# A change to a kernel

A Trainium2 kernel in Tile for eight cores. Each change is traced through the code before it is run; then its result is given, and at the end why.

## The inputs

From the reference program:

~~~python
kernel_name = 'mk_flamingo_gated_d1_seqx_r8_33a254'
~~~

The reference program's inputs, by name, type and shape, before any split over the cores:

~~~text
x: bfloat16 [16, 128, 256]
ctx_2048: bfloat16 [16, 128, 256]
g_xattn: bfloat16 [1]
g_ffn: bfloat16 [1]
L0_xattn_ssm_kernel: bfloat16 [16, 256]
L0_xattn_D: bfloat16 [16]
L0_ffn_Wg: bfloat16 [256, 8]
L0_ffn_W1: bfloat16 [8, 256, 352]
L0_ffn_W3: bfloat16 [8, 256, 352]
L0_ffn_W2: bfloat16 [8, 352, 256]
L0_ffn_sw1: bfloat16 [256, 352]
L0_ffn_sw3: bfloat16 [256, 352]
L0_ffn_sw2: bfloat16 [352, 256]
~~~

## The kernel

This version passes the check below.

~~~python
import numpy as np
import ml_dtypes
from concourse import mybir, bass
G = [list(range(8))]
BF = mybir.dt.bfloat16
HF = mybir.dt.float16
F32 = mybir.dt.float32
F32R = mybir.dt.float32r
U16 = mybir.dt.uint16
U32 = mybir.dt.uint32
ALU = mybir.AluOpType
ACT = mybir.ActivationFunctionType
AX = mybir.AxisListType
ET = mybir.EngineType
EPS = 1e-5
EIGHT = ("core_a", "core_b", "hbm")
def input_shard_spec():
    return {
        "x": (None, EIGHT, None),
        "ctx_2048": (None, EIGHT, None),
        "L0_xattn_ssm_kernel": (EIGHT, None),
        "L0_xattn_D": (EIGHT,),
        "L0_ffn_W1": (EIGHT, None, None),
        "L0_ffn_W3": (EIGHT, None, None),
        "L0_ffn_W2": (EIGHT, None, None),
    }
def kernel(tc, ins, outs):
    nc = tc.nc
    out = outs[0]
    X, C = ins["x"], ins["ctx_2048"]
    V, A, P, T, S = nc.vector, nc.scalar, nc.gpsimd, nc.tensor, nc.sync
    p = np.arange(128)
    b_, j_ = p // 8, p % 8
    before = (b_[:, None] < b_[None, :]).astype(np.float32)
    same = (b_[:, None] == b_[None, :]).astype(np.float32)
    within = same * (j_[:, None] < j_[None, :])
    bfc = np.concatenate([before, same, within - same], 1)
    iok = np.broadcast_to(np.repeat(np.arange(1, 257), 16)[None, :], (128, 4096))
    slot_base = np.broadcast_to((256.0 * np.arange(8) + 1)[None, :, None], (128, 8, 2)).reshape(128, 16)
    reset = np.ones((128, 8, 16), np.float32)
    reset[:, :, 0] = 0
    iotap = 128.0 * np.arange(16)[None, :] + p[:, None] + 1.0
    f32c = np.concatenate([iotap, slot_base, reset.reshape(128, 128)], 1).astype(np.float32)
    c_bf = nc.inline_tensor(bfc.astype(ml_dtypes.bfloat16), name="c_bf")
    c_iok = nc.inline_tensor(iok[0:1].astype(np.float16), name="c_iok")
    c_f = nc.inline_tensor(f32c, name="c_f")
    with (
        tc.sbuf_pool(name="sb", bufs=1) as sb,
        tc.sbuf_pool(name="zp", bufs=4) as zp,
        tc.sbuf_pool(name="slp", bufs=8) as slp,
        tc.psum_pool(name="pst", bufs=2) as pst,
        tc.manual_schedule(engines={ET.PE, ET.DVE, ET.Activation, ET.Pool, ET.SP}),
    ):
        psy_cm = tc.psum_pool(name="psy", bufs=3)
        psy = psy_cm.__enter__()
        def tile(shape, dt, name):
            return sb.tile(shape, dt, name=name)
        kpad = tile([1, 384], BF, "kpad")
        cc_t = tile([128, 2, 256], BF, "cc_t")
        xx_t = tile([128, 2, 256], BF, "xx_t")
        D_bf = tile([128, 2], BF, "D_bf")
        g_bf = tile([128, 2], BF, "g_bf")
        toep = tile([128, 2, 256], BF, "toep")
        K = ins["L0_xattn_ssm_kernel"]
        onesf = tile([128, 128], F32, "onesf")
        warm = tile([128, 512], BF, "warm")
        V.memset(warm[:], 1.0)
        V.memset(kpad[:, 0:128], 0.0)
        k1 = K[1:2, :]
        S.dma_start(out=toep[:, 1, :], in_=bass.AP(k1.tensor, k1.offset - 127, [[1, 128], [1, 256]]))
        S.dma_start(out=xx_t[:, 1, :], in_=X[:, 8:16, :])
        S.dma_start(out=cc_t[:, 1, :], in_=C[:, 8:16, :])
        S.dma_start(out=kpad[:, 128:384], in_=K[0:1, :])
        S.dma_start(out=D_bf[:], in_=ins["L0_xattn_D"][:].unsqueeze(0).broadcast_to([128, 2]))
        S.dma_start(out=g_bf[:, 0:1], in_=ins["g_xattn"][:].unsqueeze(0).broadcast_to([128, 1]))
        S.dma_start(out=cc_t[:, 0, :], in_=C[:, 0:8, :])
        S.dma_start(out=xx_t[:, 0, :], in_=X[:, 0:8, :])
        pre = tile([1, 8], F32, "pre")
        V.memset(onesf[:], 1.0)
        A.activation(pre[:], onesf[0:1, 0:8], ACT.Exp)
        kb = kpad[:, 128:384]
        S.dma_start(out=toep[:, 0, :], in_=bass.AP(kb.tensor, kb.offset - 127, [list(kb.ap[0]), [1, 128], [1, 256]]))
        S.dma_start(out=g_bf[:, 1:2], in_=ins["g_ffn"][:].unsqueeze(0).broadcast_to([128, 1]))
        wg = tile([128, 2, 8], BF, "wg")
        S.dma_start(out=wg[:], in_=ins["L0_ffn_Wg"].rearrange("(c p) e -> p c e", p=128))
        cbf = tile([128, 384], BF, "cbf")
        S.dma_start(out=cbf[:], in_=c_bf[:, :])
        bef, sam, wms = cbf[:, 0:128], cbf[:, 128:256], cbf[:, 256:384]
        cf = tile([128, 160], F32, "cf")
        S.dma_start(out=cf[:], in_=c_f[:, :])
        iotap_t, slotb, rst = cf[:, 0:16], cf[:, 16:32].rearrange("p (e h) -> p e h", e=8), cf[:, 32:160]
        def wload(w1, w3, w2, nm):
            a = tile([128, 2, 352], BF, nm + "1")
            b = tile([128, 2, 352], BF, nm + "3")
            c = tile([128, 3, 256], BF, nm + "2")
            S.dma_start(out=a[:], in_=w1.rearrange("(c p) f -> p c f", p=128))
            S.dma_start(out=b[:], in_=w3.rearrange("(c p) f -> p c f", p=128))
            S.dma_start(out=c[:, 0:2, :], in_=w2[0:256, :].rearrange("(c p) f -> p c f", p=128))
            S.dma_start(out=c[0:96, 2, :], in_=w2[256:352, :])
            return a, b, c
        sw = wload(ins["L0_ffn_sw1"][:, :], ins["L0_ffn_sw3"][:, :], ins["L0_ffn_sw2"][:, :], "s")
        iok_t = tile([128, 256, 16], HF, "iok_t")
        S.dma_start(out=iok_t[:].rearrange("p s k -> p (s k)"), in_=c_iok[0:1, :].broadcast_to([128, 4096]))
        ew = wload(ins["L0_ffn_W1"][0], ins["L0_ffn_W3"][0], ins["L0_ffn_W2"][0], "e")
        xn = tile([128, 2, 256], BF, "xn")
        xn_all = tile([128, 8, 2, 256], BF, "xn_all")
        msk = tile([128, 2, 8], BF, "msk")
        msk_all = tile([128, 8, 2, 8], BF, "msk_all")
        oe = tile([128, 2, 256], BF, "oe")
        oe_all = [tile([128, 8, 128], BF, f"oe_all{i}") for i in range(4)]
        fin = [tile([128, n], BF, f"fin{i}") for i, n in enumerate((128, 128, 128, 128))]
        fin_all = [tile([128, 8, 256], BF, f"fin_all{h}") for h in range(2)]
        I_bf = tile([128, 128], BF, "I_bf")
        I_f = tile([128, 128], F32, "I_f")
        J_bf = tile([128, 128], BF, "J_bf")
        up = tile([128, 128], BF, "up")
        mhalf = tile([128, 2], F32, "mhalf")
        i8 = tile([128, 8], U32, "i8")
        ctr = tile([128, 2, 128], BF, "ctr")
        ones_h = tile([128, 128], HF, "ones_h")
        def select(t, pattern, base, mult, op, init, fill):
            V.memset(t[:], init)
            P.affine_select(out=t[:], in_=t[:], pattern=pattern, base=base, channel_multiplier=mult, compare_op=op, fill=fill)
        select(I_bf, [[-1, 128]], 0, 1, ALU.not_equal, 0.0, 1.0)
        select(up, [[1, 128]], -127, 1, ALU.is_ge, 1.0, 0.0)
        select(J_bf, [[1, 128]], -127, 1, ALU.not_equal, 0.0, 1.0)
        select(I_f, [[-1, 128]], 0, 1, ALU.not_equal, 0.0, 1.0)
        P.memset(mhalf[:], -0.5)
        P.iota(i8[:], pattern=[[1, 8]], base=0, channel_multiplier=0)
        P.memset(ctr[:], -1.0 / 256)
        P.affine_select(out=ctr[:, 0, :], in_=ctr[:, 0, :], pattern=[[-1, 128]], base=0, channel_multiplier=1,
                        compare_op=ALU.not_equal, fill=255.0 / 256)
        P.memset(ones_h[:], 1.0)
        pid = V.partition_id()
        dump = [None]
        def heat(n, cols=256):
            for _ in range(n):
                T.matmul(dump[0][:, 0:cols], warm[:, 0:128], warm[:, 0:cols], start=True, stop=True)
        def new_dump(pool, tag):
            dump[0] = pool.tile([128, 512], F32, name="dump", tag=tag)
        new_dump(psy, "y")
        H = (1, 0)
        cx = [tile([128, 2, 16, 12], BF, f"cx{h}") for h in range(2)]
        ch = [tile([128, 2, 16, 8], BF, f"ch{h}") for h in range(2)]
        cl = [tile([128, 2, 16, 8], BF, f"cl{h}") for h in range(2)]
        qx = [tile([128, 2, 16, 16], F32, f"qx{h}") for h in range(2)]
        def c_transposes(h):
            pt = pst.tile([128, 2, 128], BF, name="pt", tag="pt")
            for lc in range(2):
                T.transpose(pt[:, lc, :], cc_t[:, h, lc * 128:lc * 128 + 128], I_bf[:])
            s = pt[:].rearrange("p c (b j) -> p (c b) j", j=8)
            d = cx[h][:].rearrange("p c b k -> p (c b) k")
            A.copy(d[:, :, 4:12], s)
            A.copy(d[:, :, 0:4], s[:, :, 4:8])
        def c_split(h):
            c = cx[h][:].rearrange("p c b k -> p (c b) k")[:, :, 4:12]
            f = lambda t: t[:].rearrange("p c b j -> p (c b) j")
            V.tensor_scalar(out=f(ch[h]).bitcast(U16), in0=c.bitcast(U16), scalar1=0xFFF0, scalar2=None, op0=ALU.bitwise_and)
            V.tensor_tensor(out=f(cl[h]), in0=c, in1=f(ch[h]), op=ALU.subtract)
        kvt = [[[tile([128, 784], F32R, f"kv{h}{lc}{u}") for u in range(2)] for lc in range(2)] for h in range(2)]
        def kv(engs, h, lc, u):
            c = cx[h][:, lc]
            o = kvt[h][lc][u]
            c4 = c[:, :, 4:12]
            s = (ch if u == 0 else cl)[h][:, lc]
            def win(off, step, n):
                return bass.AP(c4.tensor, c4.offset + off, [list(c4.ap[0]), [step, n], [12, 16], [1, 8]])
            if engs[0]:
                engs[0].tensor_tensor(out=o[:, 0:256].rearrange("p (s b i) -> p s b i", s=2, b=16), in0=win(0, -4, 2),
                                      in1=s.unsqueeze(1).broadcast_to([128, 2, 16, 8]), op=ALU.mult)
            if engs[1]:
                engs[1].tensor_tensor(out=o[:, 256:784].rearrange("p (d b i) -> p d b i", d=3, b=16)[:, :, :, 0:8], in0=win(-1, -1, 3),
                                      in1=s.unsqueeze(1).broadcast_to([128, 3, 16, 8]), op=ALU.mult)
        def dup(h, lc, u):
            o = kvt[h][lc][u][:, 256:784].rearrange("p (g i) -> p g i", i=11)
            A.copy(o[:, :, 8:11], o[:, :, 0:3])
        tt = tile([128, 2, 256], F32R, "tt")
        tl = tile([128, 2, 128], F32R, "tl")
        tm = tile([128, 2, 128], BF, "tm")
        DI = tile([128, 2, 128], BF, "DI")
        tg = tile([128, 2], F32, "tg")
        qs = tile([128, 2, 6], F32, "qs")
        qmv = tile([128, 2, 2], F32, "qmv")
        qve = tile([128, 2], F32, "qve")
        qrs = tile([128, 2], F32, "qrs")
        qn = tile([128, 2, 256], F32, "qn")
        def toep_mask(h):
            V.tensor_tensor(out=tm[:, h, :], in0=toep[:, h, 0:128], in1=up[:], op=ALU.mult)
        def toep_mm(h, tp, part):
            if part == 0:
                T.matmul(tp[:, 128:256], J_bf[:], toep[:, h, 128:256], start=True, stop=True)
                T.matmul(tp[:, 0:128], J_bf[:], tm[:, h, :], start=True, stop=False)
            else:
                T.matmul(tp[:, 0:128], I_bf[:], DI[:, h, :], start=False, stop=True)
                A.copy(tt[:, h, :], tp[:])
        def toep_lo(h, tp):
            V.tensor_tensor(out=tl[:, h, :], in0=tp[:, 0:128], in1=tt[:, h, 0:128].bitcast(F32), op=ALU.subtract)
        def qstats(h):
            V.bn_aggr(qmv[:, h, :], qs[:, h, :])
            V.tensor_scalar(out=qve[:, h:h + 1], in0=qmv[:, h, 1:2], scalar1=EPS, scalar2=None, op0=ALU.add)
            P.tensor_tensor(out=qrs[:, h:h + 1], in0=qve[:, h:h + 1], in1=mhalf[:, 0:1], op=ALU.pow)
        def qnorm(h):
            V.tensor_scalar(out=qrs[:, h:h + 1], in0=qrs[:, h:h + 1], scalar1=tg[:, 0:1], scalar2=None, op0=ALU.mult)
            V.tensor_scalar(out=qn[:, h, :], in0=xx_t[:, h, :], scalar1=qmv[:, h, 0:1], scalar2=qrs[:, h:h + 1], op0=ALU.subtract, op1=ALU.mult)
        def q_transposes(h):
            pt = pst.tile([128, 2, 128], F32, name="ptq", tag="pt")
            for lc in range(2):
                T.transpose(pt[:, lc, :], qn[:, h, lc * 128:lc * 128 + 128], I_f[:])
            d = qx[h][:].rearrange("p c b k -> p (c b) k")
            s = pt[:].rearrange("p c (b j) -> p (c b) j", j=8)
            A.copy(d[:, :, 4:12], s)
            d0, s4 = d[:, :, 0:4], s[:, :, 4:8]
            A.copy(bass.AP(d0.tensor, d0.offset, [list(d0.ap[0]), [16, 32], [12, 2], [1, 4]]),
                   bass.AP(s4.tensor, s4.offset, [list(s4.ap[0]), [8, 32], [-4, 2], [1, 4]]))
        def conv_passes(h, lc):
            m, s, l = tt[:, h, 0:128], tt[:, h, 128:256], tl[:, h, :]
            if lc == 0:
                return [(m, kvt[h][0][0]), (l, kvt[h][0][0]), (m, kvt[h][0][1])]
            return [(s, kvt[h][0][0]), (s, kvt[h][0][1]), (m, kvt[h][1][0]), (l, kvt[h][1][0]), (m, kvt[h][1][1])]
        def conv_tile():
            return psy.tile([128, 4, 256], F32, name="y", tag="y")
        def conv_pass(y, w, k, first, last):
            T.matmul(y[:].rearrange("p s k -> p (s k)")[:, 0:432], w, k[:, 0:432], start=first, stop=last)
            T.matmul(y[:, 2:4, 0:176], w, k[:, 432:784].rearrange("p (d i) -> p d i", d=2), start=first, stop=last)
        def conv(h, lc):
            y = conv_tile()
            ps = conv_passes(h, lc)
            for n, (w, k) in enumerate(ps):
                conv_pass(y, w, k, n == 0, n == len(ps) - 1)
            return y
        def z_tile():
            return zp.tile([128, 9, 128], F32, name="z", tag="z")
        def z_mults(h, lc, z, y, *between):
            q = qx[h][:, lc]
            q0 = q[:, :, 4:12]
            def qv(off, step, n):
                return bass.AP(q0.tensor, q0.offset + off, [list(q0.ap[0]), [step, n], [16, 16], [1, 8]])
            zz = lambda a, b: z[:, a:b].rearrange("p s (b j) -> p s b j", j=8)
            V.tensor_tensor(out=zz(0, 2), in0=y[:, 0, :].rearrange("p (s b j) -> p s b j", s=2, b=16), in1=qv(0, -4, 2), op=ALU.mult)
            if between:
                between[0]()
            y1 = y[:, 1, 0:176]
            def yv(off, step):
                return bass.AP(y1.tensor, y1.offset + off, [list(y1.ap[0]), [step, 3], [11, 16], [1, 8]])
            V.tensor_tensor(out=zz(2, 5), in0=yv(0, 256), in1=qv(-1, -1, 3), op=ALU.mult)
            for f in between[1:]:
                f()
            V.tensor_tensor(out=zz(5, 8), in0=yv(1, 257), in1=qv(1, 1, 3), op=ALU.mult)
        def conv_part(y, w, k, part, first, last):
            if part == 0:
                T.matmul(y[:, 0:432], w, k[:, 0:432], start=first, stop=last)
            else:
                T.matmul(y[:], w, k[:, 432:784].rearrange("p (d i) -> p d i", d=2), start=first, stop=last)
        def z_mults_parts(h, lc, z, ya, yb, *between):
            q0 = qx[h][:, lc][:, :, 4:12]
            def qv(off, step):
                return bass.AP(q0.tensor, q0.offset + off, [list(q0.ap[0]), [step, 2], [16, 16], [1, 8]])
            def zz(a, step):
                t = z[:, a, :]
                return bass.AP(t.tensor, t.offset, [list(t.ap[0]), [step * 128, 2], [8, 16], [1, 8]])
            def yv(t, off, step):
                return bass.AP(t.tensor, t.offset + off, [list(t.ap[0]), [step, 2], [11, 16], [1, 8]])
            a1, b2 = ya[:, 256:432], yb[:, 0, :]
            V.tensor_tensor(out=zz(0, 1), in0=ya[:, 0:256].rearrange("p (s b j) -> p s b j", s=2, b=16), in1=qv(0, -4), op=ALU.mult)
            V.tensor_tensor(out=zz(2, 3), in0=yv(a1, 0, 1), in1=qv(-1, 2), op=ALU.mult)
            for f in between:
                f()
            V.tensor_tensor(out=zz(3, 1), in0=yv(b2, 0, 176), in1=qv(-2, -1), op=ALU.mult)
            V.tensor_tensor(out=zz(6, 1), in0=yv(b2, 2, 177), in1=qv(2, 1), op=ALU.mult)
        def z_fold(z):
            P.tensor_tensor(out=z[:, 2:5], in0=z[:, 2:5], in1=z[:, 5:8], op=ALU.add)
            P.tensor_tensor(out=z[:, 0:2], in0=z[:, 0:2], in1=z[:, 2:4], op=ALU.add)
        def z_sum(h, lc, z, o, slots=range(8)):
            T.matmul(o, I_bf[:], xx_t[:, h, lc * 128:lc * 128 + 128], start=True, stop=False)
            for i in slots:
                T.matmul(o, z[:, i, :], I_f[:], is_transpose=True, start=False, stop=(i == slots[-1]))
        x1 = tile([128, 2, 256], F32, "x1")
        x1T = tile([128, 2, 128], F32, "x1T")
        xs = tile([128, 2, 2, 6], F32, "xs")
        mv = tile([128, 2, 2], F32, "mv")
        rs = tile([128, 2], F32, "rs")
        lg = tile([128, 2, 8], F32, "lg")
        lmax = tile([128, 2, 8], F32, "lmax")
        idx = tile([128, 2, 8], U32, "idx")
        nm = tile([128, 2], F32, "nm")
        ex = tile([128, 2, 8], F32, "ex")
        se = tile([128, 2], F32, "se")
        gate = tile([128, 2], F32, "gate")
        wgc = tile([128, 2, 8], F32, "wgc")
        def x_transposes(h, dst):
            pt = pst.tile([128, 2, 128], BF, name="ptx", tag="pt")
            for lc in range(2):
                T.transpose(pt[:, lc, :], xx_t[:, h, lc * 128:lc * 128 + 128], I_bf[:])
            for lc in range(2):
                A.copy(dst[lc], pt[:, lc, :])
        def centred_router(pw):
            for o in range(2):
                for i in range(2):
                    T.matmul(pw[:, o, :], ctr[:, 0 if i == o else 1, :], wg[:, i, :], start=(i == 0), stop=(i == 1))
        def logit_mm(h, lc, pl):
            T.matmul(pl[:], x1T[:, lc, :], wgc[:, lc, :], start=(lc == 0), stop=(lc == 1))
        def x1_transpose(h, lc):
            pt = pst.tile([128, 128], F32, name="ptx1", tag="pt")
            T.transpose(pt[:], x1[:, h, lc * 128:lc * 128 + 128], I_f[:])
            A.copy(x1T[:, lc, :], pt[:])
        def row_rs(h):
            P.tensor_tensor(out=rs[:, h:h + 1], in0=mv[:, h, 1:2], in1=mhalf[:, 0:1], op=ALU.pow)
        def add_eps(h):
            V.tensor_scalar(out=mv[:, h, 1:2], in0=mv[:, h, 1:2], scalar1=EPS, scalar2=None, op0=ALU.add)
        def gate_exp(h):
            A.activation(ex[:, h, :], lg[:, h, :], ACT.Exp, bias=nm[:, h:h + 1], scale=rs[:, h:h + 1], accum_out=se[:, h:h + 1])
        fin_outs = [fin_all[0][:], fin_all[1][:]]
        with tc.collective(replica_groups=G, shared_outs=[xn_all[:], msk_all[:], *[t[:] for t in oe_all]] + fin_outs, sems=9) as cc:
            def gather(dst, src, sem):
                cc.remote_dma_broadcast_einops(dst, src, remote_sem=cc.sems[sem], repeat="R p f -> S p R f")
            tp1 = pst.tile([128, 256], F32, name="tp", tag="pt")
            heat(9)
            toep_mask(1)
            V.bn_stats(qs[:, 1, :], xx_t[:, 1, :])
            qstats(1)
            toep_mm(1, tp1, 0)
            heat(2)
            c_transposes(1)
            c_split(1)
            P.tensor_tensor(out=DI[:], in0=I_bf[:].unsqueeze(1).broadcast_to([128, 2, 128]), in1=D_bf[:].unsqueeze(2).broadcast_to([128, 2, 128]), op=ALU.mult)
            A.activation(tg[:, 0:1], g_bf[:, 0:1], ACT.Tanh)
            kv((P, P), 1, 0, 1)
            heat(7)
            toep_mm(1, tp1, 1)
            kv((V, V), 1, 0, 0)
            qnorm(1)
            dup(1, 0, 0)
            heat(3)
            y10 = conv_tile()
            (p0, p1, p2) = conv_passes(1, 0)
            c_transposes(0)
            conv_pass(y10, *p0, True, False)
            dup(1, 0, 1)
            q_transposes(1)
            toep_lo(1, tp1)
            kv((V, V), 1, 1, 0)
            kv((P, P), 1, 1, 1)
            conv_pass(y10, *p1, False, False)
            conv_pass(y10, *p2, False, True)
            dup(1, 1, 0)
            c_split(0)
            toep_mask(0)
            tp0 = pst.tile([128, 256], F32, name="tp", tag="pt")
            y11 = conv_tile()
            ps11 = conv_passes(1, 1)
            conv_pass(y11, *ps11[0], True, False)
            conv_pass(y11, *ps11[1], False, False)
            toep_mm(0, tp0, 0)
            dup(1, 1, 1)
            toep_mm(0, tp0, 1)
            conv_pass(y11, *ps11[2], False, False)
            conv_pass(y11, *ps11[3], False, False)
            conv_pass(y11, *ps11[4], False, True)
            kv((P, P), 0, 0, 1)
            z10, z11, z00, z01 = (z_tile() for _ in range(4))
            def q0_stats():
                V.bn_stats(qs[:, 0, :], xx_t[:, 0, :])
            z_mults(1, 0, z10, y10, q0_stats, lambda: V.bn_aggr(qmv[:, 0, :], qs[:, 0, :]))
            V.tensor_scalar(out=qve[:, 0:1], in0=qmv[:, 0, 1:2], scalar1=EPS, scalar2=None, op0=ALU.add)
            kv((V, V), 0, 0, 0)
            P.tensor_tensor(out=qrs[:, 0:1], in0=qve[:, 0:1], in1=mhalf[:, 0:1], op=ALU.pow)
            dup(0, 0, 1)
            px10 = pst.tile([128, 144], F32, name="px10", tag="pt")
            z_sum(1, 0, z10, px10[:, 0:128])
            pw = px10[:, 128:144].rearrange("p (o e) -> p o e", o=2)
            centred_router(pw)
            dup(0, 0, 0)
            A.copy(x1[:, 1, 0:128], px10[:, 0:128])
            A.copy(wgc[:], pw)
            kv((P, P), 0, 1, 0)
            kv((None, P), 0, 1, 1)
            V.tensor_scalar(out=qrs[:, 0:1], in0=qrs[:, 0:1], scalar1=tg[:, 0:1], scalar2=None, op0=ALU.mult)
            V.tensor_scalar(out=qn[:, 0, :], in0=xx_t[:, 0, :], scalar1=qmv[:, 0, 0:1], scalar2=qrs[:, 0:1], op0=ALU.subtract, op1=ALU.mult)
            toep_lo(0, tp0)
            y00 = conv_tile()
            ps00 = conv_passes(0, 0)
            conv_pass(y00, *ps00[0], True, False)
            q_transposes(0)
            conv_pass(y00, *ps00[2], False, False)
            dup(0, 1, 0)
            conv_pass(y00, *ps00[1], False, True)
            z_mults(1, 1, z11, y11)
            kv((V, None), 0, 1, 1)
            y01 = [psy.tile(sh, F32, name=f"y01{i}", tag="y") for i, sh in enumerate(([128, 432], [128, 2, 176]))]
            ps01 = conv_passes(0, 1)
            dup(0, 1, 1)
            x_transposes(0, [z00[:, 8, :], z01[:, 8, :]])
            for i in range(4):
                conv_part(y01[0], *ps01[i], 0, i == 0, False)
            A.activation(tg[:, 1:2], g_bf[:, 1:2], ACT.Tanh)
            conv_part(y01[0], *ps01[4], 0, False, True)
            for i in range(5):
                conv_part(y01[1], *ps01[i], 1, i == 0, i == 4)
            z_fold(z11)
            z_mults(0, 0, z00, y00)
            P.tensor_tensor(out=z00[:, 0:4], in0=z00[:, 0:4], in1=z00[:, 4:8], op=ALU.add)
            P.tensor_tensor(out=z00[:, 0:2], in0=z00[:, 0:2], in1=z00[:, 2:4], op=ALU.add)
            P.tensor_tensor(out=z00[:, 0], in0=z00[:, 0], in1=z00[:, 1], op=ALU.add)
            z_mults_parts(0, 1, z01, *y01, lambda: V.bn_stats(xs[:, 1, 0, :], x1[:, 1, 0:128]))
            x1_transpose(1, 0)
            px11 = pst.tile([128, 128], F32, name="px11", tag="pt")
            z_sum(1, 1, z11, px11[:], (0, 1, 4))
            A.copy(x1[:, 1, 128:256], px11[:])
            zr = tile([128, 128], F32, "zr")
            V.tensor_reduce(out=zr[:], in_=z01[:, 2:9].rearrange("p s k -> p k s"), axis=AX.X, op=ALU.add)
            pl0 = psy.tile([128, 8], F32, name="pl0", tag="y")
            parts = [(z00[:, 8], 0), (z01[:, 0], 1), (z01[:, 1], 1), (z00[:, 0], 0), (zr[:], 1)]
            def logit_part(i):
                u, lc = parts[i]
                T.matmul(pl0[:], u, wgc[:, lc, :], start=(i == 0), stop=(i == 4))
            logit_part(0)
            logit_part(1)
            x1_transpose(1, 1)
            pl1 = pst.tile([128, 8], F32, name="pl", tag="pt")
            logit_part(2)
            logit_mm(1, 0, pl1)
            logit_mm(1, 1, pl1)
            logit_part(3)
            logit_part(4)
            pxy = [psy.tile([128, 128], F32, name=f"pxy{i}", tag="y") for i in range(2)]
            z_sum(0, 0, z00, pxy[0][:], (0,))
            for i, u in enumerate((z01[:, 0], z01[:, 1], zr[:])):
                T.matmul(pxy[1][:], u, I_f[:], is_transpose=True, start=(i == 0), stop=(i == 2))
            for lc in range(2):
                A.copy(x1[:, 0, lc * 128:lc * 128 + 128], pxy[lc][:])
            V.bn_stats(xs[:, 1, 1, :], x1[:, 1, 128:256])
            V.bn_aggr(mv[:, 1, :], xs[:, 1])
            V.max(lmax[:, 1, :], pl1[:])
            add_eps(1)
            V.max_index(idx[:, 1, :], lmax[:, 1, :], pl1[:])
            V.tensor_tensor(out=msk[:, 1, :], in0=i8[:], in1=idx[:, 1, 0:1].broadcast_to([128, 8]), op=ALU.is_equal)
            V.max(lmax[:, 0, :], pl0[:])
            V.max_index(idx[:, 0, :], lmax[:, 0, :], pl0[:])
            V.tensor_tensor(out=msk[:, 0, :], in0=i8[:], in1=idx[:, 0, 0:1].broadcast_to([128, 8]), op=ALU.is_equal)
            A.copy(lg[:, 1, :], pl1[:])
            row_rs(1)
            gather(msk_all[:].rearrange("p c h e -> p c (h e)"), msk[:].rearrange("p h e -> p (h e)"), 0)
            def x_norm(h):
                V.tensor_scalar(out=xn[:, h, :], in0=x1[:, h, :], scalar1=mv[:, h, 0:1], scalar2=rs[:, h:h + 1], op0=ALU.subtract, op1=ALU.mult)
            x_norm(1)
            for lc in range(2):
                V.bn_stats(xs[:, 0, lc, :], pxy[lc][:])
            V.bn_aggr(mv[:, 0, :], xs[:, 0])
            gather(xn_all[:, :, 1, :], xn[:, 1, :], 1)
            cc.wait_inc(cc.sems[0], 16, acquire=[msk_all[:]])
            mo = tile([128, 16], BF, "mo")
            sc16 = tile([128, 16], BF, "sc16")
            posm = tile([128, 16], HF, "posm")
            Pk = tile([128, 256, 16], BF, "Pk")
            mt = tile([128, 8, 16], BF, "mt")
            scan = tile([128, 8, 16], BF, "scan")
            V.tensor_copy(mo[:], msk_all[:].rearrange("p c h e -> p (c h) e")[:, :, bass.ds(pid, 1)].rearrange("p k o -> p (k o)"))
            add_eps(0)
            row_rs(0)
            nmr = tile([128, 1], F32, "nmr")
            P.tensor_scalar(out=nmr[:], in0=mv[:, 0, 0:1], scalar1=rs[:, 0:1], scalar2=-1.0, op0=ALU.mult, op1=ALU.mult)
            for h in H:
                P.tensor_scalar(out=nm[:, h:h + 1], in0=lmax[:, h, 0:1], scalar1=rs[:, h:h + 1], scalar2=-1.0, op0=ALU.mult, op1=ALU.mult)
            V.tensor_tensor_scan(out=sc16[:], data0=onesf[:, 0:16], data1=mo[:], initial=0.0, op0=ALU.mult, op1=ALU.add)
            xnT = tile([128, 2, 256], BF, "xnT")
            def own_transposes(h):
                pt = pst.tile([128, 2, 128], BF, name="ptn", tag="pt")
                for dc in range(2):
                    T.transpose(pt[:, dc, :], xn[:, h, dc * 128:dc * 128 + 128], I_bf[:])
                A.copy(xnT[:, :, h * 128:h * 128 + 128], pt[:])
            new_dump(pst, "pt")
            heat(4, 128)
            own_transposes(1)
            A.copy(lg[:, 0, :], pl0[:])
            A.activation(xn[:, 0, :], x1[:, 0, :], ACT.Identity, bias=nmr[:], scale=rs[:, 0:1])
            gather(xn_all[:, :, 0, :], xn[:, 0, :], 2)
            cc.wait_inc(cc.sems[1], 16, acquire=[xn_all[:, :, 1, :]])
            cc.wait_inc(cc.sems[2], 16, acquire=[xn_all[:, :, 0, :]])
            heat(6, 128)
            def hidden_mm(w, rhs, f, n0, n, ph):
                m = 128 if f < 2 else 96
                for u in range(2):
                    for dc in range(2):
                        T.matmul(ph[0:m, u, :], w[u][:, dc, f * 128:f * 128 + m], rhs[:, dc, n0:n0 + n], start=(dc == 0), stop=(dc == 1))
            def hidden_act(f, n, ph):
                m = 128 if f < 2 else 96
                sl = slp.tile([128, 256], F32, name="sl", tag="sl")
                A.activation(sl[0:m, 0:n], ph[0:m, 0, :], ACT.Silu)
                return sl
            def hidden_mul(hT, f, n0, n, ph, sl):
                m = 128 if f < 2 else 96
                V.tensor_tensor(out=hT[0:m, f, n0:n0 + n], in0=ph[0:m, 1, :], in1=sl[0:m, 0:n], op=ALU.mult)
            def ffn_out(w, hT, po, t, a=0, b=256):
                for f in range(3):
                    m = 128 if f < 2 else 96
                    T.matmul(po[:], hT[0:m, f, t * 128:t * 128 + 128], w[2][0:m, f, a:b], start=(f == 0), stop=(f == 2))
            psy_cm.__exit__(None, None, None)
            psf_cm = tc.psum_pool(name="psf", bufs=6)
            psf = psf_cm.__enter__()
            shT = tile([128, 3, 256], BF, "shT")
            def shared_hidden(h, f0, nf):
                ph = psf.tile([128, nf, 2, 128], F32, name=f"ph{h}{f0}", tag="y")
                for f in range(nf):
                    hidden_mm(sw, xnT, f0 + f, h * 128, 128, ph[:, f])
                return ph
            def shared_act(h, f0, nf, ph):
                m = 128 if f0 < 2 else 96
                sl = slp.tile([128, 2, 128], F32, name="sl", tag="sl")
                A.activation(sl[0:m, 0:nf, :], ph[0:m, :, 0, :], ACT.Silu)
                return sl
            def shared_mul(h, f0, nf, ph, sl):
                m = 128 if f0 < 2 else 96
                V.tensor_tensor(out=shT[0:m, f0:f0 + nf, h * 128:h * 128 + 128], in0=ph[0:m, :, 1, :], in1=sl[0:m, 0:nf, :], op=ALU.mult)
            pm16 = dump[0][:, 256:272]
            T.matmul(pm16, wms, mo[:], start=True, stop=False)
            T.matmul(pm16, bef, sc16[:, 15:16].broadcast_to([128, 16]), start=False, stop=False)
            T.matmul(pm16, sam, sc16[:], start=False, stop=True)
            sh1 = [(1, f0, nf, shared_hidden(1, f0, nf)) for f0, nf in ((0, 2), (2, 1))]
            V.scalar_tensor_tensor(out=posm[:].rearrange("p (h c) -> p c h", h=2), in0=pm16.rearrange("p (c h) -> p c h", h=2), scalar=1.0,
                                   in1=mo[:].rearrange("p (c h) -> p c h", h=2), op0=ALU.add, op1=ALU.mult)
            def onehots(s, h):
                V.tensor_tensor(out=Pk[:, s * 128:s * 128 + 128, h * 8:h * 8 + 8], in0=posm[:, h * 8:h * 8 + 8].unsqueeze(1).broadcast_to([128, 128, 8]),
                                in1=iok_t[:, s * 128:s * 128 + 128, h * 8:h * 8 + 8], op=ALU.is_equal)
            onehots(0, 1)
            onehots(1, 1)
            V.tensor_copy(mt[:], msk_all[:].rearrange("p c h e -> p e (c h)"))
            onehots(0, 0)
            gate_exp(1)
            gate_exp(0)
            A.activation(pre[:], onesf[0:1, 0:8], ACT.Silu)
            V.tensor_tensor_scan(out=scan[:].rearrange("p e k -> p (e k)"), data0=rst, data1=mt[:].rearrange("p e k -> p (e k)"),
                                 initial=0.0, op0=ALU.mult, op1=ALU.add)
            onehots(1, 0)
            sl1 = [shared_act(*u) for u in sh1]
            shared_mul(*sh1[0], sl1[0])
            xdT = tile([128, 2, 256], BF, "xdT")
            ehT = tile([128, 3, 256], BF, "ehT")
            order = [(c, h) for h in H for c in range(8)]
            def dispatch(s, pd, ks):
                for n in ks:
                    c, h = order[n]
                    for dc in range(2):
                        T.matmul(pd[dc], xn_all[:, c, h, dc * 128:dc * 128 + 128], Pk[:, s * 128:s * 128 + 128, h * 8 + c], start=(n == 0), stop=(n == 15))
            def evac(s, pd):
                for dc in range(2):
                    A.copy(xdT[:, dc, s * 128:s * 128 + 128], pd[dc])
            pd = [[psf.tile([128, 128], F32, name=f"pd{s}{dc}", tag="y") for dc in range(2)] for s in range(2)]
            pd = [[t[:] for t in u] for u in pd]
            dispatch(0, pd[0], range(8))
            dispatch(1, pd[1], range(8))
            own_transposes(0)
            pp = pst.tile([128, 8, 16], F32, name="pp", tag="pt")
            T.matmul(pp[:], wms, mt[:], start=True, stop=False)
            T.matmul(pp[:], bef, scan[:, :, 15:16].broadcast_to([128, 8, 16]), start=False, stop=False)
            T.matmul(pp[:], sam, scan[:], start=False, stop=True)
            own_m = mt[:].rearrange("p e (c h) -> p e c h", h=2)[:, :, bass.ds(pid, 1), :]
            own_p = pp[:].rearrange("p e (c h) -> p e c h", h=2)[:, :, bass.ds(pid, 1), :]
            own = tile([128, 8, 2], F32, "own")
            keep = tile([128, 8, 2], F32, "keep")
            V.tensor_tensor(out=own[:], in0=own_p, in1=slotb, op=ALU.add)
            V.scalar_tensor_tensor(out=keep[:], in0=own_p, scalar=256.0, in1=own_m, op0=ALU.is_lt, op1=ALU.mult)
            V.reciprocal(gate[:], se[:])
            V.tensor_tensor(out=own[:], in0=own[:], in1=keep[:], op=ALU.mult)
            shared_mul(*sh1[1], sl1[1])
            sid = tile([128, 2], F32, "sid")
            V.tensor_reduce(out=sid[:], in_=own[:].rearrange("p e h -> p h e"), axis=AX.X, op=ALU.add)
            V.tensor_scalar(out=gate[:], in0=gate[:], scalar1=tg[:, 1:2], scalar2=None, op0=ALU.mult)
            dg = tile([128, 2, 128], HF, "dg")
            for h in range(2):
                V.tensor_scalar(out=dg[:, h, :], in0=I_bf[:], scalar1=sid[:, h:h + 1], scalar2=None, op0=ALU.mult)
            dispatch(0, pd[0], range(8, 16))
            evac(0, pd[0])
            dispatch(1, pd[1], range(8, 13))
            ps_ = pst.tile([128, 256], F32, name="ps_", tag="pt")
            sl_bc = tile([128, 256], HF, "sl_bc")
            Q = tile([128, 16, 256], BF, "Q")
            half = [[2 * e + s for e in range(8)] for s in range(2)]
            def make_q(ks, eng=V):
                for k in ks:
                    eng.tensor_scalar(out=Q[:, k, :], in0=sl_bc[:], scalar1=iotap_t[:, k:k + 1], scalar2=None, op0=ALU.is_equal)
            def expert_hidden(s):
                phs = [psf.tile([128, 2, 128], F32, name=f"pe{f}", tag="y") for f in range(3)]
                sl = []
                for f in range(3):
                    hidden_mm(ew, xdT, f, s * 128, 128, phs[f])
                    sl.append(hidden_act(f, 128, phs[f]))
                return phs, sl
            def expert_mul(s, phs, sl):
                for f in range(3):
                    hidden_mul(ehT, f, s * 128, 128, phs[f], sl[f])
            oe_sems = (3, 4, 7, 8)
            def expert_out(s, i):
                pe = pst.tile([128, 128], F32, name=f"pe{s}{i}", tag="pt")
                ffn_out(ew, ehT, pe, s, i * 128, i * 128 + 128)
                A.copy(oe[:, s, i * 128:i * 128 + 128], pe[:])
                gather(oe_all[2 * s + i][:], oe[:, s, i * 128:i * 128 + 128], oe_sems[2 * s + i])
            T.matmul(ps_[:], ones_h[:], dg[:].rearrange("p h t -> p (h t)"), start=True, stop=True)
            A.copy(sl_bc[:], ps_[:])
            e0 = expert_hidden(0)
            dispatch(1, pd[1], range(13, 16))
            evac(1, pd[1])
            make_q(half[0][0:1])
            make_q(half[0][6:8], P)
            expert_mul(0, *e0)
            sh0 = [(0, 0, 2, shared_hidden(0, 0, 2))]
            sl0 = shared_act(*sh0[0])
            expert_out(0, 0)
            make_q(half[1][7:8], P)
            make_q(half[0][1:5])
            shared_mul(*sh0[0], sl0)
            e1 = expert_hidden(1)
            expert_out(0, 1)
            expert_mul(1, *e1)
            sh0.append((0, 2, 1, shared_hidden(0, 2, 1)))
            make_q(half[0][5:6])
            base = tile([128, 2, 256], F32, "base")
            def shared_out(h):
                po = psf.tile([128, 256], F32, name=f"po{h}", tag="y")
                ffn_out(sw, shT, po, h)
                return po
            pieces = [(0, 0, 128), (0, 128, 256), (1, 0, 128), (1, 128, 256)]
            pm = [psf.tile([128, 128], F32, name=f"pm{i}", tag="y") for i in range(4)]
            def combine(i, s, ns=range(8)):
                h, a, b = pieces[i]
                src = oe_all[2 * s + i % 2]
                for n in ns:
                    T.matmul(pm[i][:], Q[:, half[s][n], h * 128:h * 128 + 128], src[:, n, :], start=(s == 0 and n == 0), stop=(s == 1 and n == 7))
            sl0 = shared_act(*sh0[1])
            po1 = shared_out(1)
            expert_out(1, 0)
            expert_out(1, 1)
            shared_mul(*sh0[1], sl0)
            make_q(half[1][0:6])
            for i, sem in enumerate(oe_sems):
                cc.wait_inc(cc.sems[sem], 16, acquire=[oe_all[i][:]])
            combine(0, 0)
            po0 = shared_out(0)
            A.activation(base[:, 1, :], po1[:], ACT.Identity, scale=tg[:, 1:2])
            P.tensor_tensor(out=base[:, 1, :], in0=base[:, 1, :], in1=x1[:, 1, :], op=ALU.add)
            V.scalar_tensor_tensor(out=base[:, 0, :], in0=po0[:], scalar=tg[:, 1:2], in1=x1[:, 0, :], op0=ALU.mult, op1=ALU.add)
            make_q(half[1][6:7])
            def finish(i):
                h, a, b = pieces[i]
                combine(i, 1)
                V.scalar_tensor_tensor(out=fin[i][:], in0=pm[i][:], scalar=gate[:, h:h + 1], in1=base[:, h, a:b], op0=ALU.mult, op1=ALU.add)
                cc.remote_dma_broadcast_einops(
                    fin_all[h][:, :, a:b], fin[i][:].rearrange_multi_partition("(b j) l -> b j l", j=8),
                    remote_sem=cc.sems[5 + h], repeat="R b j l -> S (b R) j l")
            combine(2, 0)
            combine(1, 0, range(0, 4))
            finish(0)
            combine(1, 0, range(4, 8))
            finish(1)
            finish(2)
            combine(3, 0)
            finish(3)
            for h in range(2):
                cc.wait_inc(cc.sems[5 + h], 32, acquire=[fin_all[h][:]])
            psf_cm.__exit__(None, None, None)
        for h in range(2):
            (S if h == 0 else A).dma_start(out=out.rearrange("b (c h j) l -> h (b c) (j l)", h=2, j=8)[h], in_=fin_all[h][:].rearrange("p j l -> p (j l)"))
~~~

## The check

Each version is built for the chip and then run in the instruction-level simulator with its race detector on. The run must end, and the outputs must be finite and agree with the reference within bounds. A version can fail by a data race, a semaphore race, a deadlock, NaN or inf, wrong values, a read of memory that it has not written, or a refusal by the build. The simulator fills memory that was never written with NaN and refuses most reads of bytes that still belong to an earlier tile. Tile gives a tile its slot at its first write; tiles of one tag take their slots in the order in which the code first writes them, while other ready work may be reordered; a deadlock over slots is found when the kernel is built. The race detector takes semaphore waits and drains, with what follows from them, as order. Queue order serves between TensorE's matmuls and transposes, except in the row-tile case below; on another engine it does not order a compute instruction's write after an earlier compute instruction's read, whatever the distance. It also counts as data races, when nothing orders them, two engines on one PSUM bank and 32-partition quadrant, reads included; two matmuls from different row tiles of one tiling mode into one bank and quadrant; and two Pool instructions in which different Q7 cores both read or both write the same 16 partitions, the cores being counted from each operand's start partition. A wait on an engine's compute instruction covers its earlier compute instructions. Most reads of SBUF or PSUM bytes last written under another tensor's name are refused, padding included.

## Change 1, to the kernel above

~~~diff
--- before.py
+++ after.py
@@ -1,6 +1,7 @@
 import numpy as np
 import ml_dtypes
 from concourse import mybir, bass
+from concourse.libnrt import ArmIdentity, PhysicalAddress, get_dma_mask_from_physical
 G = [list(range(8))]
 BF = mybir.dt.bfloat16
 HF = mybir.dt.float16
@@ -109,7 +110,7 @@
         oe = tile([128, 2, 256], BF, "oe")
         oe_all = [tile([128, 8, 128], BF, f"oe_all{i}") for i in range(4)]
         fin = [tile([128, n], BF, f"fin{i}") for i, n in enumerate((128, 128, 128, 128))]
-        fin_all = [tile([128, 8, 256], BF, f"fin_all{h}") for h in range(2)]
+        fin_d = nc.dram_tensor("fin_d", [16, 8, 2, 8, 256], BF)
         I_bf = tile([128, 128], BF, "I_bf")
         I_f = tile([128, 128], F32, "I_f")
         J_bf = tile([128, 128], BF, "J_bf")
@@ -309,7 +310,7 @@
             V.tensor_scalar(out=mv[:, h, 1:2], in0=mv[:, h, 1:2], scalar1=EPS, scalar2=None, op0=ALU.add)
         def gate_exp(h):
             A.activation(ex[:, h, :], lg[:, h, :], ACT.Exp, bias=nm[:, h:h + 1], scale=rs[:, h:h + 1], accum_out=se[:, h:h + 1])
-        fin_outs = [fin_all[0][:], fin_all[1][:]]
+        fin_outs = [fin_d[:]]
         with tc.collective(replica_groups=G, shared_outs=[xn_all[:], msk_all[:], *[t[:] for t in oe_all]] + fin_outs, sems=9) as cc:
             def gather(dst, src, sem):
                 cc.remote_dma_broadcast_einops(dst, src, remote_sem=cc.sems[sem], repeat="R p f -> S p R f")
@@ -643,9 +644,6 @@
                 h, a, b = pieces[i]
                 combine(i, 1)
                 V.scalar_tensor_tensor(out=fin[i][:], in0=pm[i][:], scalar=gate[:, h:h + 1], in1=base[:, h, a:b], op0=ALU.mult, op1=ALU.add)
-                cc.remote_dma_broadcast_einops(
-                    fin_all[h][:, :, a:b], fin[i][:].rearrange_multi_partition("(b j) l -> b j l", j=8),
-                    remote_sem=cc.sems[5 + h], repeat="R b j l -> S (b R) j l")
             combine(2, 0)
             combine(1, 0, range(0, 4))
             finish(0)
@@ -654,8 +652,18 @@
             finish(2)
             combine(3, 0)
             finish(3)
-            for h in range(2):
-                cc.wait_inc(cc.sems[5 + h], 32, acquire=[fin_all[h][:]])
+            for arm in tc.SwitchCoreId([ET.Pool, ET.SP, ET.Activation], n=128):
+                rank, chip = arm.logical % 8, arm.pa.phys // 8 * 8
+                root = next(chip + k for k in range(8) if ArmIdentity(chip + k, n=128).logical % 8 == 0)
+                to = PhysicalAddress.from_phys(root, node_id=arm.node_id_4)
+                mask = get_dma_mask_from_physical(arm.pa.phys, root)
+                for i, (h, a, b) in enumerate(pieces):
+                    cc.remote_dma(fin_d[:, rank, h, :, a:b], fin[i][:], remote_sem=cc.sems[5 + h],
+                                  pid=to.pnc, routing_id=to.rid, dma_engine_mask=mask)
+                if rank == 0:
+                    n_eng = sum(bin(get_dma_mask_from_physical(chip + k, root)).count("1") for k in range(8))
+                    for h in range(2):
+                        cc.wait_inc(cc.sems[5 + h], 2 * n_eng, acquire=[fin_d[:, :, h]])
+                        (S if h == 0 else A).dma_start(out=out.rearrange("b (c h j) l -> h b c (j l)", h=2, j=8)[h],
+                                                       in_=fin_d[:, :, h].rearrange("b c j l -> b c (j l)"))
             psf_cm.__exit__(None, None, None)
-        for h in range(2):
-            (S if h == 0 else A).dma_start(out=out.rearrange("b (c h j) l -> h (b c) (j l)", h=2, j=8)[h], in_=fin_all[h][:].rearrange("p j l -> p (j l)"))
~~~

### Trace

1. The diff, hunk by hunk.
- Import: adds `ArmIdentity`, `PhysicalAddress` and `get_dma_mask_from_physical`.
- Buffers: removes the two SBUF tiles `fin_all[h]`, each [128, 8, 256] BF, and adds the DRAM tensor `fin_d` [16, 8, 2, 8, 256] BF.
- `fin_outs` becomes `[fin_d[:]]` and stays in `shared_outs`; `sems=9` is unchanged.
- `finish(i)` loses its broadcast on `cc.sems[5 + h]`; the matmuls and the `fin[i]` write stay.
- The wait of 32 per half is replaced by a `SwitchCoreId` over Pool, SP and Activation. Each arm has four `remote_dma` sends, and the rank 0 arm has two waits and two output DMAs.
- The last loop of output DMAs, run on every core, goes away.

2. Names. `fin_all` was used in its creation, `fin_outs`, `finish`, the wait and the last loop. All five places change, so no stale reference remains. `ET` and `bass` are already imported. `pieces` and `fin` are in scope at the switch, and `i` is bound by `enumerate`. SBUF use falls by 2 × 4096 bytes per partition, so no space question arises.

3. Layout of a send. `pieces` is `(0,0,128), (0,128,256), (1,0,128), (1,128,256)`. First trip: `fin_d[:, rank, 0, :, 0:128]` is [16, 8, 128], or 16384 elements; `fin[0][:]` is [128, 128], or 16384 elements. The source partition is b*8+j, with b of 16 and j of 8, which is the order that the removed `"(b j) l -> b j l"` gave. Destination strides are 32768 elements for b, 256 for j and 1 for l. Walking b, then j, then l visits the source as partition, then column, so the flat orders agree. The shapes have different rank, 3 against 2, and the destination pair (b j) does not merge, since 8 × 256 is 2048 and not 32768. Does the builder refuse unequal ranks with equal counts? The deciding lines of `remote_dma` are left out. The SBUF side keeps its partition in dim 0 and does not step partitions in a later dim, which is the DMA form that the Trainium skill's page on DMA warns about. Nothing printed refuses it.

4. Do the sends cover `fin_d`? Pieces 0 and 1 cover columns 0:128 and 128:256 of half 0 for one rank; pieces 2 and 3 do the same for half 1. Over ranks 0 to 7 this gives 8 × 4 × 16384 = 524288 elements, and 16 × 8 × 2 × 8 × 256 = 524288. Every element is written once, and no two senders overlap.

5. Who receives? `chip` is the physical id rounded down to a multiple of 8. `root` is the first core of those eight whose logical id is 0 modulo 8. All eight arms of a chip compute the same `root`, and the arm with `rank == 0` is that core. So the sends and the wait meet at one core. For rank 0 the target is itself; its mask is computed by the same call and counted in the same sum.

6. Semaphore count. Each rank sends two pieces per half on `cc.sems[5 + h]`, so sem 5 gets pieces 0 and 1, and sem 6 pieces 2 and 3. `n_eng` sums the set bits of `get_dma_mask_from_physical(chip + k, root)` for k of 0 to 7, with the arguments each sender uses. With one increment per engine named in the mask, the total per half is 2 × `n_eng`, exactly the wait. Against the old constant: 32 per half was two broadcasts of 16 in all, thus 2 per sender per piece. Masks of two engines would give `n_eng` 16 and the same 32. Could a wait pass with data missing? The threshold equals every increment that can arrive, so a partial set cannot meet it. The Trainium skill's DMA page warns that intermediate values do not tell which bytes have landed; only the full total is used here. On ranks 1 to 7 these semaphores receive nothing and nobody waits for them, so no hang follows.

7. Writers of `fin[i]` against the sends. `V.scalar_tensor_tensor(out=fin[i][:], ...)` runs for i of 0, 1, 2, 3 before the switch in program order. The arms read the same tiles through `remote_dma`, so the dependence is DVE to DMA and is tracked by the tile. `fin[i]` is never rewritten, so a late-reading send cannot meet a later write.

8. Output side. `fin_d[:, :, h]` is [16, 8, 8, 256], and (j l) is contiguous, giving [16, 8, 2048]. `out` is [16, 128, 256]; c of 8, h of 2 and j of 8 make the 128, and `[h]` leaves [16, 8, 2048]. Row c*16 + h*8 + j is the rank's token, the same mapping as the old (b c), where the repeat axis R sat innermost. Each output DMA follows a `wait_inc` that acquires the very slice it reads, so the bytes were written by all eight ranks. S serves h=0 and A serves h=1, both among the switch's engines.

9. Does the removed broadcast take an ordering with it? It read `fin[i]` and fed `fin_all`, which only the removed output DMA read. The `pm` slots are freed by the `fin[i]` writes, which stay. `psf_cm.__exit__` still follows the last use of the pool. Nothing else relied on sems 5 and 6.

10. Ranks 1 to 7 no longer write `out`. Is their copy compared? The kernel replicated it on all eight; the printed lines do not say which core's copy the check reads. If every core's is read, seven stay unwritten and hold NaN. The change selects `rank == 0` with care, which fits an output taken from the first core, yet no printed line settles it.

11. Weighing. Layout, coverage, counts and ordering close on printed lines. Two matters stay with unseen lines: the unequal ranks in `remote_dma`, and which copies of `out` are read. No certain fault is found. The riskiest new access is rank 0's read of `fin_d[:, :, h]`, closed by `cc.wait_inc(cc.sems[5 + h], 2 * n_eng, acquire=[fin_d[:, :, h]])`. The forecast is a pass, with unwritten outputs on the other cores as the main doubt.

Verdict before the run: it passes the check (chance of passing: 64 in 100).

### Result

The version passed the check.

## Why change 1 passed

A near version deadlocked:

~~~text
concourse.bass_interp.DeadlockException: Deadlock detected!
 Core 0 deadlocked waiting for Sem106 (collective_5_88), sem=192 is_ge 256 in instruction I-3031
 Core 0 deadlocked waiting for Sem107 (collective_6_88), sem=192 is_ge 256 in instruction I-3029
~~~

From that version to this one:

~~~diff
--- before.py
+++ after.py
@@ -662,8 +662,7 @@
                                   pid=to.pnc, routing_id=to.rid, dma_engine_mask=mask)
                 if rank == 0:
-                    n_eng = bin(mask).count("1")
-                    print("mask", hex(mask))
+                    n_eng = sum(bin(get_dma_mask_from_physical(chip + k, root)).count("1") for k in range(8))
                     for h in range(2):
-                        cc.wait_inc(cc.sems[5 + h], 2 * 8 * n_eng, acquire=[fin_d[:, :, h]])
+                        cc.wait_inc(cc.sems[5 + h], 2 * n_eng, acquire=[fin_d[:, :, h]])
                         (S if h == 0 else A).dma_start(out=out.rearrange("b (c h j) l -> h b c (j l)", h=2, j=8)[h],
                                                        in_=fin_d[:, :, h].rearrange("b c j l -> b c (j l)"))
~~~

The easiest place to break was the awaited total on the root's semaphores 5 and 6. Each core makes two sends per half there, with a mask computed for its own route: `mask = get_dma_mask_from_physical(arm.pa.phys, root)`. The masks need not be equally wide, so the root must add up all eight senders: `n_eng = sum(bin(get_dma_mask_from_physical(chip + k, root)).count("1") for k in range(8))`, and then wait for `2 * n_eng`.

The near version counted only the bits of the root's own mask and multiplied by 8. Its message shows a wait for 256 on both semaphores, so that mask has 256 / 16 = 16 bits. Only 192 arrived: the eight masks hold 192 / 2 = 96 bits, 80 of them from the other seven senders. The sum therefore makes the wait 192, the whole of what arrives, and the wait can neither hang nor pass on a partial set.

The deciding rule is in the code and borne out by the message: the announced count must equal what the senders' masks deliver. `acquire=[fin_d[:, :, h]]` then orders the output DMA after that count. On the other cores, which announce nothing on these slots, the join after the switch pads their arms up to the largest total.

The trace in hindsight. The forecast was right. Step 6 decided it, by matching `2 * n_eng` to the masks the senders use.

Step 6 also holds a false sentence: on ranks 1 to 7 "these semaphores receive nothing and nobody waits for them". Every announced count is waited for at the kernel's end, and those ranks do not hang because the join pads their arms up to the largest count.

Its one increment per mask bit was a guess that the run bears out. Its trial of two-engine masks was a guess that does not hold: the total is 96 bits and the wait 192, not 32.

The result settles two doubts that rested on left-out lines: the build accepts the unequal ranks of step 3, and the check accepts an output written by rank 0 alone, step 10.

To carry over. When a broadcast is replaced by `remote_dma` sends with per-route engine masks, check that the receiver's awaited count sums the mask bits of every sender rather than multiplying one core's.
